# A change to a kernel

A Trainium2 kernel in raw Bass. Each change is traced through the code before it is run; then its result is given, and at the end why.

## The inputs

From the reference program:

~~~python
kernel_name = 'mk_vit_tower_d1_tok_img1024_r4_3a5fec'
~~~

The reference program's inputs, by name, type and shape:

~~~text
x: float32 [32, 3, 96, 96]
L0_tok_W_lin: float32 [256, 768]
L0_tok_b_lin: float32 [256]
L0_tok_class_token: float32 [1, 1, 256]
L0_tok_position_embeddings: float32 [1, 37, 256]
L0_attn_Wq: float32 [256, 256]
L0_attn_Wk: float32 [256, 256]
L0_attn_Wv: float32 [256, 256]
L0_attn_Wc: float32 [256, 256]
L0_ffn_w1: float32 [1024, 256]
L0_ffn_conv_w: float32 [1024, 1, 3]
L0_ffn_conv_b: float32 [1024]
L0_ffn_w2: float32 [256, 1024]
~~~

## The kernel

This version passes the check below. Parts that the changes do not touch are left out, as marked.

~~~python
import concourse.bass as bass
from concourse import mybir
from contextlib import ExitStack
def vit_tower(nc: bass.Bass, x, w_lin, b_lin, cls, pos, wq, wk, wv, wc, w1, conv_w, conv_b, w2, out):
    fp32 = mybir.dt.float32
    fp32r = mybir.dt.float32r
    bf16 = mybir.dt.bfloat16
    ALU = mybir.AluOpType
    ACT = mybir.ActivationFunctionType
    AX = mybir.AxisListType
    P = 128
    B, C, H, W = x.shape
    D, F = w_lin.shape
    HID = w1.shape[0]
    PS = 16
    HP, WP = H // PS, W // PS
    L = HP * WP + 1
    KF = F // P
    KD = D // P
    KH = HID // P
    HB = 16
    NHALF = B // HB
    TI = P // L
    SIZES = [8, 9, 9, 6]
    assert sum(SIZES) == B
    G = len(SIZES)
    FIRST = [sum(SIZES[:g]) for g in range(G)]
    T = [n * L for n in SIZES]
    TILES = [[(i * L, min(TI, n - i) * L) for i in range(0, n, TI)] for n in SIZES]
    NT = [len(tiles) for tiles in TILES]
    DONE = [sum(NT[:g]) for g in range(G + 1)]
    TM, NTM = max(T), max(NT)
    R = TI * L
    EPS_LN, EPS_K, EPS_Q = 1e-5, 1e-6, 1e-5
    ROUND = 1.5 * 2.0 ** 23
    QMAX = 127.0
    BANK = 512
    NPAIR = 4
    BY_POOL = (1, 3)
    def tiles(name, g):
        return [(name + "01", g)] + [(name + "2", g)] * (NT[g] > 2)
    def step_uses(g):
        f, e = g - 1, g - 2
        up, down, nxt = f >= 0, e >= 0, g + 1 < G
        use = [("v", g)] + (tiles("f2_", g - 3) if g >= 3 else []) + [("q", g)]
        use += [("emb01", g + 1)] * (nxt and g > 0) + [("xqT", f)] * up + [("w2T",)] * (g == 1)
        use += [("scale", e)] * down + [("x", 1, k) for k in range(KF)] * (g == 0)
        use += [("emb2", g + 1)] * (nxt and NT[min(g + 1, G - 1)] > 2)
        use += [("w1T",)] * (g == 0) + [("f1", f, i) for i in range(KH // 2 - 1)] * up + tiles("wc", g)
        use += [("f1", f, KH // 2 - 1)] * up + (tiles("f2_", e) if g == G - 1 else [])
        return use + [("hnT", g + 1), ("k", g + 1)] * nxt
    ring = [("lin", 0), ("lin", 1)] + [("x", 0, k) for k in range(KF)]
    ring += tiles("emb", 0) + [("emb01", 1), ("wsum",), ("hnT", 0), ("k", 0)]
    ring += [u for g in range(G) for u in step_uses(g)]
    ring += [("xqT", G - 1)] + [("f1", G - 1, i) for i in range(KH // 2)]
    ring += [("scale", G - 2), ("scale", G - 1)] + tiles("f2_", G - 2) + tiles("f2_", G - 1)
    pair_of = {key: n % NPAIR for n, key in enumerate(ring)}
    before = {key: ring[n - NPAIR] for n, key in enumerate(ring) if n >= NPAIR}
    with ExitStack() as ctx:
        def sb(name, shape, dt=fp32):
            return ctx.enter_context(nc.sbuf_tensor(name, shape, dt))
        def channels(name, k, dt=fp32, at=None, pitch=None):
            flat = sb(name, [P, k * TM], dt)[:, :] if at is None else at.bitcast(dt)
            if pitch:
                return lambda g: flat[:, :k * pitch].rearrange("p (k t) -> p k t", k=k)[:, :, :T[g]]
            return lambda g: flat[:, :k * T[g]].rearrange("p (k t) -> p k t", k=k)
        def sem(name):
            return ctx.enter_context(nc.semaphore(name))
        x_flat = sb("x_flat", [P, C * PS * W])
        x_sb = x_flat[:HB * HP, :].rearrange("p (c m) -> p c m", c=C)
        x_r = sb("x_r", [HB * HP, C, WP, PS * PS])
        lin_sb = sb("lin_sb", [P, KD, F])
        linT = sb("linT", [P, KF, D])
        wq_sb, wk_sb, wv_sb, wc_sb = (sb(n, [P, KD, D]) for n in ("wq_sb", "wk_sb", "wv_sb", "wc_sb"))
        w1q = sb("w1q", [P, KH, D], bf16)
        w2q = sb("w2q", [P, KD, HID], bf16)
        w1T = sb("w1T", [P, KD, KH, P], fp32r)
        w2T = sb("w2T", [P, KH, D], bf16)
        cw_sb = sb("cw_sb", [P, KH, 3])
        cb_sb = sb("cb_sb", [P, KH])
        pos_sb = sb("pos_sb", [R, D])
        add_sb = sb("add_sb", [R, D])
        ident = sb("ident", [P, P])
# ... lines 84 to 127 left out
        even = [t + t % 2 for t in T]
        xq_parts = [sb(name, [P, KD * max(even)], fp32r) for name in ("xq_hi", "xq_lo")]
        hi_padded, lo_padded = (
            lambda g, flat=flat: flat[:, :KD * even[g]].rearrange("p (k t) -> p k t", k=KD) for flat in xq_parts)
        xq_hi, xq_lo = (lambda g, part=part: part(g)[:, :, :T[g]] for part in (hi_padded, lo_padded))
        y_flat = sb("y", [P, KH * TM])
        y = channels("y", KH, fp32, y_flat[:, :], TM)
        act_h = channels("act_h", KH, fp32, x_flat[:, 2 * KD * TM:(2 * KD + KH) * TM], TM)
        hmax = sb("hmax", [P, TM])
        hmax_a = kv_sb(SIZES.index(max(SIZES)))[:, 0, :]
        amax2 = sb("amax2", [R, NTM])
        amc2 = sb("amc2", [R, NTM])
        inv2 = sb("inv2", [R, NTM])
        step2 = sb("step2", [R, 2, NTM])
        s_rep = sb("s_rep", [R, NTM, P])
        s_row = sb("s_row", [P, TM])
        z_flat = sb("z", [P, KH * TM])
        z = channels("z", KH, fp32, z_flat[:, :], TM)
        w1_sb = z_flat[:, :KH * D]
# ... lines 147 to 150 left out
        act_of, z_of, q2_of = ([buf(g) for g in range(G - 1)] + [channels("", KH, dt, at)(G - 1)] for buf, dt, at in (
            (act_h, fp32, last[0]), (z, fp32, last[1]), (q2, bf16, last[2])))
        pairs = [ctx.enter_context(nc.psum_tensor(f"pair{i}", [P, 2, BANK], fp32)) for i in range(NPAIR)]
        def pair(key):
            return pairs[pair_of[key]]
# ... lines 156 to 174 left out
                             "amc1_ok", "inv1_ok", "fac1_ok"))
        qr_ok, xq_ok, hi_ok, lo_ok = (sem(n) for n in ("qr_ok", "xq_ok", "hi_ok", "lo_ok"))
        tap1_ok, tap0_ok, conv_ok, silu_ok, hmax_ok, am2_ok, amc2_ok, inv2_ok, step2_ok, rep_ok, row_ok = (
            sem(n) for n in ("tap1_ok", "tap0_ok", "conv_ok", "silu_ok", "hmax_ok", "am2_ok", "amc2_ok", "inv2_ok",
                             "step2_ok", "rep_ok", "row_ok"))
        z_ok, q2_ok, out_ok, mv_init = sem("z_ok"), sem("q2_ok"), sem("out_ok"), sem("mv_init")
        nm1_ok = sem("nm1_ok")
        xTv_ok = sem("xTv_ok")
        busy_ok = sem("busy_ok")
        tap2_ok, tap2_added, zv_ok, regrouped, gate_ok, hmaxh_ok, down_ok, last_ok = (
            sem(n) for n in (
            "tap2_ok", "tap2_added", "zv_ok", "regrouped", "gate_ok", "hmaxh_ok", "down_ok", "last_ok"))
        def roots1(g):
            return DONE[2] + g - 1
        def emptied(key):
            what, n = key[0], (key[1] if len(key) > 1 else 0)
            two, all_ = DONE[n] + min(2, NT[n]), DONE[n + 1]
            return {
                "lin": (lin_ok, n + 1), "x": (xT_ok, n * KF + key[-1] + 1 if what == "x" else 0),
                "emb01": (h1_ok, two), "emb2": (h1_ok, all_), "hnT": (hnT_ok, n + 1),
                "k": (k_ok, n + 1), "v": (kv_ok, n + 1), "q": (tq_ok, n + 1),
                "wc01": (h2_ok, two), "wc2": (h2_ok, all_), "xqT": (lo_ok, n + 1),
                "wsum": (wmean_d, 1), "w1T": (w1T_ok, 1), "w2T": (w2T_ok, 1),
                "f1": (conv_ok, n * (KH // 2) + key[-1] + 1 if what == "f1" else 0), "scale": (row_ok, n + 1),
                "f2_01": (down_ok, two), "f2_2": (down_ok, all_),
            }[what]
        def by_pool(f, i):
            return i in BY_POOL and (f, i) < (G - 2, 1)
        def own_taps(f, i):
            return 2 * sum(not by_pool(a, b) for a in range(f + 1) for b in range(KH // 2) if (a, b) < (f, i))
        def by_dve(f):
            return KH // 4 if f == G - 1 else 0
# ... lines 207 to 211 left out
        def _(sp):
            def load_x(half):
                for c in range(C):
                    if half >= 1:
                        sp.wait_ge(patches_ok, (half - 1) * C + c + 1)
                    sp.dma_start(x_sb[:, c, :], x_v[c, half * HB:(half + 1) * HB]).then_inc(x_in[half][c], 16)
            sp.dma_start(lin_sb[:, :, :], w_lin.rearrange("(k p) f -> p k f", p=P)).then_inc(lin_in, 16)
            load_x(0)
            for w_sb, w in ((wk_sb, wk), (wv_sb, wv), (wq_sb, wq)):
                sp.dma_start(w_sb[:, :, :], w.rearrange("(k p) e -> p k e", p=P)).then_inc(attn_w_in, 16)
            sp.dma_start(w1_sb[:, :], w1.rearrange("(p j) d -> p (j d)", j=KH)).then_inc(w1_in, 16)
            sp.dma_start(w2_sb[:, :].rearrange("p (k h) -> p k h", k=KD),
                         w2.rearrange("(k p) h -> p k h", p=P)).then_inc(w2_in, 16)
            sp.dma_start(wc_sb[:, :, :], wc.rearrange("(k p) e -> p k e", p=P)).then_inc(wc_in, 16)
            sp.dma_start(cw_sb[:, :, :], conv_w.rearrange("(p j) o k -> p j (o k)", j=KH)).then_inc(conv_in, 16)
            sp.dma_start(cb_sb[:, :], conv_b.rearrange("(p j) -> p j", j=KH)).then_inc(conv_in, 16)
# ... lines 228 to 243 left out
        def _(pool):
# ... lines 245 to 261 left out
            def inv_root_tile(g, j):
                pool.wait_ge(var1_ok, DONE[g] + j + 1)
                nc.gpsimd.tensor_tensor(rstd1[:, j:j + 1], var1[:, j:j + 1], minus_half[:R, j:j + 1],
                                        ALU.pow).then_inc(rstd1_ok, 1)
            def normalise_tile(g, j):
                n = TILES[g][j][1]
                pool.wait_ge(nm1_ok, 1)
                pool.wait_ge(rstd1_ok, DONE[g] + j + 1)
                nc.gpsimd.tensor_scalar(hn[:n, j, :], h1[:n, g % 2, j, :], nmean1[:n, j:j + 1], rstd1[:n, j:j + 1],
                                        ALU.add, ALU.mult).then_inc(hn_ok, 1)
            def inv_root(var, rstd, var_ok, rstd_ok, g):
                pool.wait_ge(var_ok, roots1(g) if var is var1 else g + 1)
                nc.gpsimd.tensor_tensor(rstd[:, :], var[:, :], minus_half[:R, :], ALU.pow).then_inc(rstd_ok, 1)
            def regroup(half):
                for c in range(C):
                    pool.wait_ge(x_in[half][c], 16)
                    pool.wait_ge(x_ps, (half - 1) * KF + (c + 1) * KF // C)
                    nc.gpsimd.tensor_scalar(x_r[:, c, :, :].rearrange("r w (p q) -> r w p q", q=PS),
                                            x_sb[:, c, :].rearrange("r (p w q) -> r w p q", p=PS, q=PS), 1.0, 1.0,
                                            ALU.mult, ALU.mult).then_inc(regrouped, 1)
            def normalise(g):
                if g >= 1:
                    pool.wait_ge(hnT_ps, g)
                pool.wait_ge(rstd1_ok, roots1(g))
                for j, (t0, n) in enumerate(TILES[g]):
                    nc.gpsimd.tensor_scalar(hn[:n, j, :], h1[:n, g % 2, j, :], nmean1[:n, j:j + 1],
                                            rstd1[:n, j:j + 1], ALU.add, ALU.mult).then_inc(hn_ok, 1)
            def centre(g):
                if g >= 1:
                    pool.wait_ge(qr_ok, DONE[g])
                pool.wait_ge(var2_ok, g + 1)
                for j, (t0, n) in enumerate(TILES[g]):
                    nc.gpsimd.tensor_scalar(cen[:n, j, :], h2[:n, g % 3, j, :], nmean2[:n, j:j + 1], 1.0, ALU.add,
                                            ALU.mult).then_inc(cen_ok, 1)
            def gate(g):
                pool.wait_ge(tq_ok, g + 1)
                nc.gpsimd.tensor_scalar(tq(g), tq(g), 1.0, 1.0, ALU.add, ALU.mult).then_inc(gate_ok, 1)
                pool.wait_ge(gate_ok, g + 1)
                pool.wait_ge(kvsum_ok, g + 1)
                if g >= 1:
                    pool.wait_ge(o_ok, g)
                nc.gpsimd.tensor_tensor(mix(g), kvsum(g), tq(g), ALU.mult).then_inc(mix_ok, 1)
            def round_tokens(g):
                if g >= 1:
                    pool.wait_ge(xqT_ps, g)
                pool.wait_ge(fac1_ok, g + 1)
                for j, (t0, n) in enumerate(TILES[g]):
                    pool.wait_ge(qr_ok, DONE[g] + j + 1)
                    nc.gpsimd.tensor_scalar(xq[:n, j, :], qr[:n, j, :], -ROUND, step1[:n, j:j + 1], ALU.add,
                                            ALU.mult).then_inc(xq_ok, 1)
            def add_last_tap(f, i):
                pool.wait_ge(conv_ok, f * (KH // 2) + i + 1)
                yv, uv = (t[:, 2 * i:2 * i + 2, :].rearrange("p k (i l) -> p k i l", l=L)[:, :, :, :L - 1]
                          for t in (y(f), act_of[f]))
                nc.gpsimd.tensor_tensor(yv, yv, uv, ALU.add).then_inc(tap2_added, 1)
            def add_residual(f):
                for j, (t0, n) in enumerate(TILES[f]):
                    pool.wait_ge(down_ok, DONE[f] + j + 1)
                    nc.gpsimd.tensor_tensor(o_sb[:n, f % 2, j, :], o_sb[:n, f % 2, j, :], h2[:n, f % 3, j, :],
                                            ALU.add).then_inc(out_ok, 1)
            def scale_hidden(f):
                pool.wait_ge(row_ok, f + 1)
                for i in range(by_dve(f), KH // 2):
                    if 1 <= f < G - 1:
                        pool.wait_ge(q2_ok, KH // 2 * (f - 1) + i + 1)
                    nc.gpsimd.tensor_tensor(z_of[f][:, 2 * i:2 * i + 2, :], act_of[f][:, 2 * i:2 * i + 2, :],
                                            s_row[:, :T[f]].unsqueeze(1).to_broadcast([P, 2, T[f]]),
                                            ALU.mult).then_inc(z_ok, 1)
            pool.wait_ge(small_ok, 1)
            for j in range(NT[0]):
# ... lines 332 to 364 left out
        def _(pe):
            def take(key):
                if key in before:
                    pe.wait_ge(*emptied(before[key]))
                    if before[key][0] == "x":
                        pe.wait_ge(xTv_ok, before[key][1] * KF + before[key][2] + 1)
                return pair(key)
            def keep_busy(ps, n):
                for _ in range(n):
                    nc.tensor.matmul(ps[:, 1, :2 * P], busy[:, :P], busy[:, :], start=True, stop=True)
# ... lines 375 to 387 left out
            def transpose_x(half):
                for k in range(KF):
                    c, f0 = k // 2, (k % 2) * P
                    ps = take(("x", half, k))
                    if half == 0 and k % 2 == 0:
                        keep_busy(ps, (18, 8, 12)[c])
                    pe.wait_ge(regrouped if half else patches_ok, c + 1)
                    n = HB * HP
                    for wp in range(WP):
                        at = (wp % 3) * n
                        last = nc.tensor.transpose(ps[:, wp // 3, at:at + n], x_r[:, c, wp, f0:f0 + P], ident[:n, :n])
                    last.then_inc(x_ps, 1)
            def embed(g, j):
                t0, n = TILES[g][j]
                ps = take(("emb01" if j == 0 else "emb2", g)) if j != 1 else pair(("emb01", g))
                if g == 0 and j == 0:
                    keep_busy(ps, 4)
                for copied in (xT_ok, xTv_ok):
                    pe.wait_ge(copied, KF * ((FIRST[g] + (t0 + n) // L - 1) // HB + 1))
                for k in range(KF):
                    last = nc.tensor.matmul(ps[:n, j % 2, :D], xT[:, k, FIRST[g] * L + t0:FIRST[g] * L + t0 + n], linT[:, k, :],
                                            start=(k == 0), stop=(k == KF - 1))
                last.then_inc(emb_ps, 1)
            def to_channels(g, key, src, src_ok, signal):
                ps = take((key, g))
                for j, (t0, n) in enumerate(TILES[g]):
                    pe.wait_ge(src_ok, DONE[g] + j + 1)
                    for d in range(KD):
                        last = nc.tensor.transpose(ps[:, d, t0:t0 + n], src[:n, j, d * P:(d + 1) * P], ident[:n, :n])
                last.then_inc(signal, 1)
            def project(g, key, w_sb, signal):
                ps = take((key, g))
                pe.wait_ge(hnT_ok, g + 1)
                for e in range(KD):
                    for d in range(KD):
                        last = nc.tensor.matmul(ps[:, e, :T[g]], w_sb[:, d, e * P:(e + 1) * P], hnT(g)[:, d, :],
                                                start=(d == 0), stop=(d == KD - 1))
                last.then_inc(signal, 1)
            def attn_out(g):
                pe.wait_ge(o_ok, g + 1)
                for j, (t0, n) in enumerate(TILES[g]):
                    if j != 1:
                        ps = take(("wc01" if j == 0 else "wc2", g))
                    for d in range(KD):
                        last = nc.tensor.matmul(ps[:n, j % 2, :D], o_t(g)[:, d, t0:t0 + n], wc_sb[:, d, :],
                                                start=(d == 0), stop=(d == KD - 1))
                    last.then_inc(wc_ps, 1)
            def ffn_up(f, i):
                if i == 0:
                    pe.wait_ge(lo_ok, f + 1)
                    pe.wait_ge(w1T_ok, 1)
                ps = take(("f1", f, i))
                for b in range(2):
                    n = 0
                    for part in (hi_padded, lo_padded):
                        for d in range(KD):
                            last = nc.tensor.matmul(ps[:, b, :even[f]], w1T[:, d, 2 * i + b, :], part(f)[:, d, :],
                                                    start=(n == 0), stop=(n == 2 * KD - 1))
                            n += 1
                last.then_inc(f1_ps, 1)
            def ffn_max(f):
                pe.wait_ge(hmax_ok, f + 1)
                ps = take(("scale", f))
                for j, (t0, n) in enumerate(TILES[f]):
                    last = nc.tensor.transpose(ps[:n, 0, j * P:(j + 1) * P], hmax[:, t0:t0 + n], ident[:, :])
                last.then_inc(max_ps, 1)
            def ffn_row(f):
                pe.wait_ge(rep_ok, f + 1)
                ps = pair(("scale", f))
                for j, (t0, n) in enumerate(TILES[f]):
                    last = nc.tensor.transpose(ps[:, 1, t0:t0 + n], s_rep[:n, j, :], ident[:n, :n])
                last.then_inc(row_ps, 1)
            def down_banks(f):
                ps = take(("f2_01", f))
                return list(zip([ps[:, 0], ps[:, 1]] + ([take(("f2_2", f))[:, 0]] if NT[f] > 2 else []), TILES[f]))
            def down_chunks(f, banks, k0, k1):
                for k in range(k0, k1):
                    pe.wait_ge(q2_ok, KH // 2 * f + k // 2 + 1)
                    for ps, (t0, n) in banks:
                        last = nc.tensor.matmul(ps[:n, :D], q2_of[f][:, k, t0:t0 + n], w2T[:, k, :],
                                                start=(k == 0), stop=(k == KH - 1))
                        if k == KH - 1:
                            last.then_inc(f2_ps, 1)
            def ffn_down(f):
                pe.wait_ge(w2T_ok, 1)
                ps = take(("f2_01", f))
                down_chunks(f, [(ps[:, j], tile) for j, tile in enumerate(TILES[f][:2])], 0, KH)
                if NT[f] > 2:
                    ps = take(("f2_2", f))
                    down_chunks(f, [(ps[:, 0], TILES[f][2])], 0, KH)
            def weight_sum():
                pe.wait_ge(wabs_ok, 2)
                pe.wait_ge(ones_ok, 1)
                ps = take(("wsum",))
                nc.tensor.matmul(ps[:, 0, 0:2], ones[:, :], wabs[:, :], start=True, stop=True).then_inc(wsum_ps, 1)
            def transpose_up_weights():
                pe.wait_ge(identb_ok, 1)
                pe.wait_ge(w1q_ok, 1)
                ps = take(("w1T",))[:, :, :].bitcast(bf16)
                for d in range(KD):
                    for k in range(KH):
                        last = nc.tensor.transpose(ps[:, d, k * P:(k + 1) * P], w1q[:, k, d * P:(d + 1) * P],
                                                   ident_b[:, :])
                last.then_inc(w1T_ps, 1)
            def transpose_down_weights():
                pe.wait_ge(w2q_ok, 1)
                ps = take(("w2T",))[:, :, :].bitcast(bf16)
                w2v = w2q[:, :, :].rearrange("p d (c k) -> p d k c", k=KH)
                for k in range(KH):
                    for d in range(KD):
                        at = (k % 4) * D + d * P
                        last = nc.tensor.transpose(ps[:, k // 4, at:at + P], w2v[:, d, k, :], ident_b[:, :])
                last.then_inc(w2T_ps, 1)
# ... lines 501 to 511 left out
            for g in range(G):
# ... lines 513 to 516 left out
                project(g, "q", wq_sb, q_ps)
                if 0 < g < G - 1:
                    embed(g + 1, 0)
                if f >= 0:
                    to_channels(f, "xqT", xq, xq_ok, xqT_ps)
                if 0 < g < G - 1:
                    embed(g + 1, 1)
                if g == 1:
                    transpose_down_weights()
                if e >= 0:
                    ffn_max(e)
                if g == 0:
                    transpose_x(1)
                if g + 1 < G and NT[g + 1] > 2:
                    embed(g + 1, 2)
                if e >= 0:
                    ffn_row(e)
                if f >= 0:
                    for i in range(KH // 2 - 1):
                        ffn_up(f, i)
                if g == 0:
                    transpose_up_weights()
                    pe.wait_ge(wc_in, 16)
                attn_out(g)
                if f >= 0:
                    ffn_up(f, KH // 2 - 1)
                if g == G - 1:
                    ffn_down(e)
                if g + 1 < G:
                    to_channels(g + 1, "hnT", hn, hn_ok, hnT_ps)
                    project(g + 1, "k", wk_sb, k_ps)
            to_channels(G - 1, "xqT", xq, xq_ok, xqT_ps)
            for i in range(KH // 2):
                ffn_up(G - 1, i)
            ffn_max(G - 2)
# ... lines 552 to 559 left out
        def _(act):
# ... lines 561 to 575 left out
            def collect_x(half):
                for k in range(KF):
                    act.wait_ge(x_ps, half * KF + k + 1)
                    n = HB * HP
                    dst = xT_v[:, k, half * HB:(half + 1) * HB, 1:].rearrange("p b (hp wp) -> p wp b hp", wp=WP)
                    nc.scalar.copy(dst[:, :3], pair(("x", half, k))[:, 0, :3 * n].rearrange(
                        "p (w b h) -> p w b h", w=3, b=HB)).then_inc(xT_ok, 1)
            def evacuate(key, ps_ready, count, dst, done):
                act.wait_ge(ps_ready, count)
                nc.scalar.copy(dst, pair(key)[:, :, :T[key[1]]]).then_inc(done, 1)
            def keys_exp(g):
                act.wait_ge(k_ps, g + 1)
                if g >= 1:
                    act.wait_ge(ksum_ok, g)
                nc.scalar.activation(k_sb(g), pair(("k", g))[:, :, :T[g]], ACT.Exp).then_inc(k_ok, 1)
            def query_tanh(g):
                act.wait_ge(q_ps, g + 1)
                if g >= 1:
                    act.wait_ge(o_ok, g)
                nc.scalar.activation(tq(g), pair(("q", g))[:, :, :T[g]], ACT.Tanh, scale=0.5).then_inc(tq_ok, 1)
            def scale_tokens(g):
                act.wait_ge(fac1_ok, g + 1)
                if g >= 1:
                    act.wait_ge(xq_ok, DONE[g])
                for j, (t0, n) in enumerate(TILES[g]):
                    nc.scalar.activation(qr[:n, j, :], cen[:n, j, :], ACT.Identity, bias=round_sb[:n, :],
                                         scale=fac1[:n, j:j + 1]).then_inc(qr_ok, 1)
            def conv_middle(f, i):
                act.wait_ge(f1_ps, f * (KH // 2) + i + 1)
                if f >= 1:
                    act.wait_ge(silu_ok, (f - 1) * (KH // 2) + i + 1)
                for b in range(2):
                    k = 2 * i + b
                    nc.scalar.activation(y(f)[:, k, :], pair(("f1", f, i))[:, b, :T[f]], ACT.Identity, bias=cb_sb[:, k:k + 1],
                                         scale=cw_sb[:, k, 1:2]).then_inc(tap1_ok, 1)
                if by_pool(f, i):
                    if f >= 1:
                        act.wait_ge(z_ok, (f - 1) * (KH // 2) + i + 1)
                        act.wait_ge(hmax_ok, f)
                    for b in range(2):
                        k = 2 * i + b
                        src = pair(("f1", f, i))[:, b, :T[f]].rearrange("p (i l) -> p i l", l=L)[:, :, 1:]
                        dst = act_of[f][:, k, :].rearrange("p (i l) -> p i l", l=L)[:, :, :L - 1]
                        nc.scalar.activation(dst, src, ACT.Copy, scale=cw_sb[:, k, 2:3]).then_inc(tap2_ok, 1)
            def silu(f, i):
                act.wait_ge(conv_ok, f * (KH // 2) + i + 1)
                if by_pool(f, i):
                    act.wait_ge(tap2_added, f * len(BY_POOL) + BY_POOL.index(i) + 1)
                if 1 <= f < G - 1:
                    act.wait_ge(z_ok, (f - 1) * (KH // 2) + i + 1)
                    act.wait_ge(hmax_ok, f)
                nc.scalar.activation(act_of[f][:, 2 * i:2 * i + 2, :], y(f)[:, 2 * i:2 * i + 2, :],
                                     ACT.Silu).then_inc(silu_ok, 1)
            def scale_down(f):
                act.wait_ge(step2_ok, f + 1)
                for j, (t0, n) in enumerate(TILES[f]):
                    act.wait_ge(f2_ps, DONE[f] + j + 1)
                    if f >= 2:
                        act.wait_ge(stored[f % 2], 32 * sum(NT[f % 2:f:2]))
                    ps = pair(("f2_01" if j < 2 else "f2_2", f))
                    nc.scalar.activation(o_sb[:n, f % 2, j, :], ps[:n, j % 2, :D], ACT.Copy,
                                         scale=step2[:n, f % 2, j:j + 1]).then_inc(down_ok, 1)
            def scale_row(f):
                act.wait_ge(inv2_ok, f + 1)
                nc.scalar.copy(s_rep[:, :, :], inv2[:, :].unsqueeze(2).to_broadcast([R, NTM, P])).then_inc(rep_ok, 1)
                act.wait_ge(row_ps, f + 1)
                if f >= 1:
                    act.wait_ge(z_ok, f * (KH // 2))
                nc.scalar.copy(s_row[:, :T[f]], pair(("scale", f))[:, 1, :T[f]]).then_inc(row_ok, 1)
            def weight_sums():
                magnitudes = h2_all[:, :, :, :].rearrange("p a b d -> p (a b d)")[:, :KH * D]
                for n, (w_sb, w_in) in enumerate(((w1_sb, w1_in), (w2_sb, w2_in))):
                    act.wait_ge(w_in, 16)
                    if n >= 1:
                        act.wait_ge(wabs_ok, n)
                    nc.scalar.activation(magnitudes, w_sb[:, :], ACT.Abs, accum_out=wabs[:, n:n + 1]).then_inc(wabs_ok, 1)
            def collect_hi(g):
                act.wait_ge(xqT_ps, g + 1)
                if g >= 1:
                    act.wait_ge(f1_ps, g * (KH // 2))
                nc.scalar.copy(xq_hi(g), pair(("xqT", g))[:, :, :T[g]]).then_inc(hi_ok, 1)
# ... lines 657 to 659 left out
            def keys(g):
                if g >= 1:
                    act.wait_ge(q_ps, g)
                evacuate(("hnT", g), hnT_ps, g + 1, hnT(g), hnT_ok)
                keys_exp(g)
# ... lines 665 to 667 left out
            nc.scalar.activation(w2_sb[:, :], w2_sb[:, :], ACT.Identity, bias=round_sb[:, :],
                                 scale=wscale[:, 1:2]).then_inc(w2r_d, 1)
            for g in range(G):
                f, e = g - 1, g - 2
# ... lines 672 to 674 left out
                if g == 0:
                    collect_x(1)
                    act.wait_ge(w1T_ps, 1)
                    nc.scalar.copy(w1T[:, :, :, :].rearrange("p d k c -> p d (k c)"),
                                   pair(("w1T",))[:, :, :].bitcast(bf16)).then_inc(w1T_ok, 1)
                if f >= 0:
                    collect_hi(f)
                if g == 1:
                    act.wait_ge(w2T_ps, 1)
                    nc.scalar.copy(w2T[:, :, :].rearrange("p (a b) d -> p a (b d)", a=2),
                                   pair(("w2T",))[:, :, :].bitcast(bf16)).then_inc(w2T_ok, 1)
                if e >= 0:
                    scale_row(e)
                if f >= 0:
                    for i in range(KH // 2):
                        conv_middle(f, i)
                        if g == G - 1 and i >= 1:
                            silu(f, i - 1)
                if g + 1 < G:
                    keys(g + 1)
                    if f >= 0:
                        for i in range(KH // 2):
                            silu(f, i)
                    if e >= 0:
                        scale_down(e)
            scale_tokens(G - 1)
# ... lines 701 to 715 left out
        def _(dve):
            def regroup(c):
                dve.wait_ge(x_in[0][c], 16)
                nc.vector.tensor_copy(x_r[:, c, :, :].rearrange("r w (p q) -> r w p q", q=PS),
                                      x_sb[:, c, :].rearrange("r (p w q) -> r w p q", p=PS, q=PS)).then_inc(
                                          patches_ok, 1)
            def collect_second_bank(half, k0, k1):
                n = HB * HP
                for k in range(k0, k1):
                    dve.wait_ge(x_ps, half * KF + k + 1)
                    dst = xT_v[:, k, half * HB:(half + 1) * HB, 1:].rearrange("p b (hp wp) -> p wp b hp", wp=WP)
                    nc.vector.tensor_copy(dst[:, 3:6], pair(("x", half, k))[:, 1, :3 * n].rearrange(
                        "p (w b h) -> p w b h", w=3, b=HB)).then_inc(xTv_ok, 1)
            def embed_add(g, j):
                    t0, n = TILES[g][j]
                    if g >= 2:
                        dve.wait_ge(h2_ok, DONE[g - 1])
                    dve.wait_ge(emb_ps, DONE[g] + j + 1)
                    ps = pair(("emb01" if j < 2 else "emb2", g))
                    nc.vector.tensor_tensor(h1[:n, g % 2, j, :], ps[:n, j % 2, :D], pos_sb[:n, :], ALU.add).then_inc(h1_ok, 1)
            def moments(g, src, src_ok, st, mvv, nmean, var, st_ok, mv_ok, var_ok):
                for j, (t0, n) in enumerate(TILES[g]):
                    dve.wait_ge(src_ok, DONE[g] + j + 1)
                    nc.vector.bn_stats(st[:n, j, :], src[:n, g % src.shape[1], j, :]).then_inc(st_ok, 1)
                for j, (t0, n) in enumerate(TILES[g]):
                    dve.wait_ge(st_ok, DONE[g] + j + 1)
                    nc.vector.bn_aggr(mvv[:n, j, :], st[:n, j, :]).then_inc(mv_ok, 1)
                dve.wait_ge(mv_ok, DONE[g + 1])
                nc.vector.tensor_scalar(nmean[:, :], mvv[:, :, 0], -1.0, None, ALU.mult)
                nc.vector.tensor_scalar(var[:, :], mvv[:, :, 1], EPS_LN, None, ALU.add).then_inc(var_ok, 1)
            def key_values(g):
                dve.wait_ge(v_ps, g + 1)
                dve.wait_ge(k_ok, g + 1)
                nc.vector.tensor_tensor(kv_sb(g), pair(("v", g))[:, :, :T[g]], k_sb(g), ALU.mult).then_inc(kv_ok, 1)
                first = k_sb(g).rearrange("p d (i l) -> p d i l", l=L)[:, :, :, 0]
                dve.wait_ge(kv_ok, g + 1)
                nc.vector.tensor_scalar(first, first, EPS_K, None, ALU.add).then_inc(keps_ok, 1)
            def running_sums(g):
                dve.wait_ge(start_ok, 1)
                dve.wait_ge(keps_ok, g + 1)
                nc.vector.tensor_tensor_scan(ksum(g).rearrange("p d t -> p (d t)"), image_start[:, :KD * T[g]],
                                             k_sb(g).rearrange("p d t -> p (d t)"), 0.0, ALU.mult,
                                             ALU.add).then_inc(ksum_ok, 1)
                nc.vector.tensor_tensor_scan(kvsum(g).rearrange("p d t -> p (d t)"), image_start[:, :KD * T[g]],
                                             kv_sb(g).rearrange("p d t -> p (d t)"), 0.0, ALU.mult,
                                             ALU.add).then_inc(kvsum_ok, 1)
            def keys_reciprocal(g, d):
                dve.wait_ge(ksum_ok, g + 1)
                nc.vector.reciprocal(krec(g)[:, d, :], ksum(g)[:, d, :]).then_inc(krec_ok, 1)
            def running_mean(g):
                dve.wait_ge(krec_ok, KD * (g + 1))
                dve.wait_ge(mix_ok, g + 1)
                if g >= 1:
                    dve.wait_ge(wc_ps, DONE[g])
                nc.vector.tensor_tensor(o_t(g), mix(g), krec(g), ALU.mult).then_inc(o_ok, 1)
            def residual(g):
                if g >= 3:
                    dve.wait_ge(out_ok, DONE[g - 2])
                for j, (t0, n) in enumerate(TILES[g]):
                    dve.wait_ge(wc_ps, DONE[g] + j + 1)
                    ps = pair(("wc01" if j < 2 else "wc2", g))
                    nc.vector.scalar_tensor_tensor(h2[:n, g % 3, j, :], ps[:n, j % 2, :D], 0.5, h1[:n, g % 2, j, :], ALU.mult,
                                                   ALU.add).then_inc(h2_ok, 1)
            def token_scales(g):
# ... lines 780 to 788 left out
                dve.wait_ge(am1_ok, g + 1)
                nc.vector.tensor_scalar(step1[:, :], amax1[:, :], EPS_Q, 1.0 / QMAX, ALU.max, ALU.mult).then_inc(amc1_ok, 1)
                dve.wait_ge(amc1_ok, g + 1)
                nc.vector.reciprocal(inv1[:, :], step1[:, :]).then_inc(inv1_ok, 1)
                dve.wait_ge(inv1_ok, g + 1)
                nc.vector.tensor_tensor(fac1[:, :], inv1[:, :], rstd2[:, :], ALU.mult)
                nc.vector.tensor_scalar(step1[:, :], step1[:, :], wmean[:R, 0:1], None, ALU.mult).then_inc(fac1_ok, 1)
            def collect_lo(g):
                dve.wait_ge(hi_ok, g + 1)
                nc.vector.tensor_tensor(xq_lo(g), pair(("xqT", g))[:, :, :T[g]], xq_hi(g).bitcast(fp32),
                                        ALU.subtract).then_inc(lo_ok, 1)
            def conv_sides(f, i):
                ps = pair(("f1", f, i))
                yv = y(f).rearrange("p k (i l) -> p k i l", l=L)
                if by_pool(f, i):
                    dve.wait_ge(tap2_ok, 2 * (f * len(BY_POOL) + BY_POOL.index(i) + 1))
                for b in range(2):
                    k, v = 2 * i + b, ps[:, b, :T[f]].rearrange("p (i l) -> p i l", l=L)
# ... lines 807 to 815 left out
                        dve.wait_ge(tap0_ok, done + b + 1)
                        last = nc.vector.scalar_tensor_tensor(yv[:, k, :, :L - 1], v[:, :, 1:], cw_sb[:, k, 2:3],
                                                              yv[:, k, :, :L - 1], ALU.mult, ALU.add)
                last.then_inc(conv_ok, 1)
            def largest(f, k0, k1, to):
                dve.wait_ge(silu_ok, f * (KH // 2) + k1 // 2)
                return nc.vector.tensor_reduce(to, act_of[f][:, k0:k1, :].rearrange("p k t -> p t k"), AX.X, ALU.max,
                                               apply_absolute_value=True)
            def hidden_max(f):
                if f >= 1:
                    dve.wait_ge(max_ps, f)
                largest(f, 0, KH, hmax[:, :T[f]]).then_inc(hmax_ok, 1)
            def hidden_max_first(f):
                largest(f, 0, KH // 2, hmax_a[:, :T[f]]).then_inc(hmaxh_ok, 1)
            def hidden_max_second(f):
                dve.wait_ge(max_ps, f)
                largest(f, KH // 2, KH, hmax[:, :T[f]]).then_inc(hmaxh_ok, 1)
                dve.wait_ge(hmaxh_ok, 2 * (f - G + 3))
                nc.vector.tensor_tensor(hmax[:, :T[f]], hmax[:, :T[f]], hmax_a[:, :T[f]], ALU.max).then_inc(hmax_ok, 1)
            def hidden_scales(f):
                dve.wait_ge(max_ps, f + 1)
                ps = pair(("scale", f))
                for j, (t0, n) in enumerate(TILES[f]):
                    last = nc.vector.tensor_reduce(amax2[:n, j:j + 1], ps[:n, 0, j * P:(j + 1) * P], AX.X, ALU.max)
                last.then_inc(am2_ok, 1)
                dve.wait_ge(am2_ok, f + 1)
                nc.vector.tensor_scalar(amc2[:, :], amax2[:, :], EPS_Q, 1.0 / QMAX, ALU.max, ALU.mult).then_inc(amc2_ok, 1)
                dve.wait_ge(amc2_ok, f + 1)
                nc.vector.reciprocal(inv2[:, :], amc2[:, :]).then_inc(inv2_ok, 1)
                nc.vector.tensor_scalar(step2[:, f % 2, :], amc2[:, :], wmean[:R, 1:2], None, ALU.mult).then_inc(step2_ok, 1)
            def quantise_hidden(f, i0=0, i1=KH // 2):
                for i in range(by_dve(f)):
                    dve.wait_ge(row_ok, f + 1)
                    nc.vector.tensor_tensor(z_of[f][:, 2 * i:2 * i + 2, :], act_of[f][:, 2 * i:2 * i + 2, :],
                                            s_row[:, :T[f]].unsqueeze(1).to_broadcast([P, 2, T[f]]),
                                            ALU.mult).then_inc(zv_ok, 1)
                for i in range(i0, i1):
                    if i < by_dve(f):
                        dve.wait_ge(zv_ok, i + 1)
                    else:
                        dve.wait_ge(z_ok, f * (KH // 2) + i + 1 - by_dve(f))
                    if 1 <= f < G - 1:
                        dve.wait_ge(f2_ps, DONE[f])
                    nc.vector.tensor_scalar(q2_of[f][:, 2 * i:2 * i + 2, :], z_of[f][:, 2 * i:2 * i + 2, :], ROUND, ROUND, ALU.add,
                                            ALU.subtract).then_inc(q2_ok, 1)
            def finish_last():
                f = G - 1
                dve.wait_ge(step2_ok, G)
                for j, (t0, n) in enumerate(TILES[f]):
                    dve.wait_ge(f2_ps, DONE[f] + j + 1)
                    if f >= 2:
                        dve.wait_ge(stored[f % 2], 32 * sum(NT[f % 2:f:2]))
                    ps = pair(("f2_01" if j < 2 else "f2_2", f))
                    nc.vector.scalar_tensor_tensor(o_sb[:n, f % 2, j, :], ps[:n, j % 2, :D], step2[:n, f % 2, j:j + 1],
                                                   h2[:n, f % 3, j, :], ALU.mult, ALU.add).then_inc(last_ok, 1)
            nc.vector.memset(busy[:, :], 1.0).then_inc(busy_ok, 1)
            regroup(0)
# ... lines 873 to 883 left out
            def first_moments(g):
                moments(g, h1, h1_ok, stats, mv, nmean1, var1, st1_ok, mv1_ok, var1_ok)
            def second_moments(g):
                moments(g, h2, h2_ok, stats2, mv2, nmean2, var2, st2_ok, mv2_ok, var2_ok)
            def round_up_weights():
                dve.wait_ge(wscale_ok, 1)
                nc.vector.tensor_scalar(w1_sb[:, :], w1_sb[:, :], wscale[:, 0:1], ROUND, ALU.mult,
                                        ALU.add).then_inc(w1r_d, 1)
                dve.wait_ge(w1r_d, 1)
                nc.vector.tensor_scalar(w1_sb[:, :], w1_sb[:, :], -ROUND, 1.0, ALU.add, ALU.min).then_inc(w1r_d, 1)
            def clip_up_weights():
                dve.wait_ge(w1r_d, 2)
                nc.vector.tensor_scalar(w1q[:, :, :].rearrange("p a b -> p (a b)"), w1_sb[:, :], -1.0, None,
                                        ALU.max).then_inc(w1q_ok, 1)
            def clip_down_weights():
                dve.wait_ge(w2r_d, 1)
                nc.vector.tensor_scalar(w2_sb[:, :], w2_sb[:, :], -ROUND, 1.0, ALU.add, ALU.min).then_inc(w2r_d, 1)
                dve.wait_ge(w2r_d, 2)
                nc.vector.tensor_scalar(w2q[:, :, :].rearrange("p a b -> p (a b)"), w2_sb[:, :], -1.0, None,
                                        ALU.max).then_inc(w2q_ok, 1)
            def tile_moments(g, j):
                n, done = TILES[g][j][1], DONE[g] + j + 1
                embed_add(g, j)
                dve.wait_ge(h1_ok, done)
                nc.vector.bn_stats(stats[:n, j, :], h1[:n, g % 2, j, :]).then_inc(st1_ok, 1)
                dve.wait_ge(st1_ok, done)
                nc.vector.bn_aggr(mv[:n, j, :], stats[:n, j, :]).then_inc(mv1_ok, 1)
                dve.wait_ge(mv1_ok, done)
                nc.vector.tensor_scalar(var1[:, j:j + 1], mv[:, j, 1:2], EPS_LN, None, ALU.add).then_inc(var1_ok, 1)
            def tile_normalise(g, j):
                n = TILES[g][j][1]
                if g >= 1:
                    dve.wait_ge(hnT_ps, g)
                dve.wait_ge(rstd1_ok, DONE[g] + j + 1)
                nc.vector.tensor_scalar(hn[:n, j, :], h1[:n, g % 2, j, :], mv[:n, j, 0:1], rstd1[:n, j:j + 1],
                                        ALU.subtract, ALU.mult).then_inc(hn_ok, 1)
# ... lines 920 to 924 left out
            nc.vector.tensor_scalar(wmean[:, :], pair(("wsum",))[:, 0, 0:2], 1.0 / (HID * D), 1e-5, ALU.mult,
                                    ALU.max).then_inc(wmean_d, 1)
            dve.wait_ge(wmean_d, 1)
            nc.vector.reciprocal(wscale[:, :], wmean[:, :]).then_inc(wscale_ok, 1)
# ... lines 929 to 933 left out
            for g in range(G):
                f, e = g - 1, g - 2
                if f >= 0:
                    token_scales(f)
                key_values(g)
                running_sums(g)
                if g == 0:
                    collect_second_bank(1, 0, KF)
                    clip_up_weights()
                if e >= 0:
                    hidden_max(e)
                keys_reciprocal(g, 0)
                if 0 < g < G - 1:
                    embed_add(g + 1, 0)
                if e >= 0:
                    hidden_scales(e)
                if f >= 0:
                    collect_lo(f)
                keys_reciprocal(g, 1)
                if 0 < g < G - 1:
                    embed_add(g + 1, 1)
                running_mean(g)
                if 0 < g < G - 1 and NT[g + 1] > 2:
                    embed_add(g + 1, 2)
                if 0 < g < G - 1:
                    first_moments(g + 1)
                if g == 0:
                    tile_moments(1, 2)
                    nc.vector.tensor_scalar(nmean1[:, 2:3], mv[:, 2, 0:1], -1.0, None, ALU.mult).then_inc(nm1_ok, 1)
                    clip_down_weights()
# ... lines 964 to 996 left out
_INS = ['x', 'L0_tok_W_lin', 'L0_tok_b_lin', 'L0_tok_class_token', 'L0_tok_position_embeddings', 'L0_attn_Wq',
        'L0_attn_Wk', 'L0_attn_Wv', 'L0_attn_Wc', 'L0_ffn_w1', 'L0_ffn_conv_w', 'L0_ffn_conv_b', 'L0_ffn_w2']
_OUTS = [((32, 37, 256), 'float32')]
def kernel(**inputs):
# ... lines 1001 to 1006 left out
    for name in _INS:
        a = _np.ascontiguousarray(inputs[name])
        arrays[f"in_{name}_dram"] = a
        args.append(nc.dram_tensor(f"in_{name}_dram", a.shape, _mybir.dt.from_np(a.dtype), kind="ExternalInput").ap())
    for i, (shape, dtype) in enumerate(_OUTS):
        dt = _mybir.dt.from_np(_np.dtype(dtype))
        args.append(nc.dram_tensor(f"out_{i}_dram", shape, dt, kind="ExternalOutput").ap())
# ... lines 1014 to 1018 left out
~~~

## The check

Each version is built for the chip and then run in the instruction-level simulator with its race detector on. The run must end, and the outputs must be finite and agree with the reference within bounds. A version can fail by a data race, a semaphore race, a deadlock, NaN or inf, wrong values, a read of memory that it has not written, or a refusal by the build. The simulator fills memory that was never written with NaN and refuses most reads of bytes that still belong to an earlier tile.

## Change 1, to the kernel above

~~~diff
--- before.py
+++ after.py
@@ -44,10 +44,10 @@
         up, down, nxt = f >= 0, e >= 0, g + 1 < G
         use = [("v", g)] + (tiles("f2_", g - 3) if g >= 3 else []) + [("q", g)]
         use += [("emb01", g + 1)] * (nxt and g > 0) + [("xqT", f)] * up + [("w2T",)] * (g == 1)
-        use += [("scale", e)] * down + [("x", 1, k) for k in range(KF)] * (g == 0)
+        use += [("f1", f, 0)] * up + [("scale", e)] * down + [("x", 1, k) for k in range(KF)] * (g == 0)
         use += [("emb2", g + 1)] * (nxt and NT[min(g + 1, G - 1)] > 2)
-        use += [("w1T",)] * (g == 0) + [("f1", f, i) for i in range(KH // 2 - 1)] * up + tiles("wc", g)
-        use += [("f1", f, KH // 2 - 1)] * up + (tiles("f2_", e) if g == G - 1 else [])
+        use += [("w1T",)] * (g == 0) + [("f1", f, 1)] * up + tiles("wc", g)
+        use += [("f1", f, i) for i in range(2, KH // 2)] * up + (tiles("f2_", e) if g == G - 1 else [])
         return use + [("hnT", g + 1), ("k", g + 1)] * nxt
     ring = [("lin", 0), ("lin", 1)] + [("x", 0, k) for k in range(KF)]
     ring += tiles("emb", 0) + [("emb01", 1), ("wsum",), ("hnT", 0), ("k", 0)]
@@ -71,6 +71,8 @@
         x_r = sb("x_r", [HB * HP, C, WP, PS * PS])
         lin_sb = sb("lin_sb", [P, KD, F])
         linT = sb("linT", [P, KF, D])
+        lin_flat = lin_sb[:, :, :].rearrange("p d f -> p (d f)")
+        tap2 = [lin_flat[:, n * 2 * TM:(n + 1) * 2 * TM].rearrange("p (b t) -> p b t", b=2) for n in range(len(BY_POOL))]
         wq_sb, wk_sb, wv_sb, wc_sb = (sb(n, [P, KD, D]) for n in ("wq_sb", "wk_sb", "wv_sb", "wc_sb"))
         w1q = sb("w1q", [P, KH, D], bf16)
         w2q = sb("w2q", [P, KD, HID], bf16)
@@ -134,6 +136,7 @@
         y = channels("y", KH, fp32, y_flat[:, :], TM)
         act_h = channels("act_h", KH, fp32, x_flat[:, 2 * KD * TM:(2 * KD + KH) * TM], TM)
         hmax = sb("hmax", [P, TM])
+        hpair = sb("hpair", [P, 2, TM])
         hmax_a = kv_sb(SIZES.index(max(SIZES)))[:, 0, :]
         amax2 = sb("amax2", [R, NTM])
         amc2 = sb("amc2", [R, NTM])
@@ -181,9 +184,9 @@
         nm1_ok = sem("nm1_ok")
         xTv_ok = sem("xTv_ok")
         busy_ok = sem("busy_ok")
-        tap2_ok, tap2_added, zv_ok, regrouped, gate_ok, hmaxh_ok, down_ok, last_ok = (
+        tap2_ok, tap2_added, zv_ok, regrouped, gate_ok, hmaxh_ok, hpair_ok, abs_ok, down_ok, last_ok = (
             sem(n) for n in (
-            "tap2_ok", "tap2_added", "zv_ok", "regrouped", "gate_ok", "hmaxh_ok", "down_ok", "last_ok"))
+            "tap2_ok", "tap2_added", "zv_ok", "regrouped", "gate_ok", "hmaxh_ok", "hpair_ok", "abs_ok", "down_ok", "last_ok"))
         def roots1(g):
             return DONE[2] + g - 1
         def emptied(key):
@@ -311,8 +314,8 @@
                                             ALU.mult).then_inc(xq_ok, 1)
             def add_last_tap(f, i):
                 pool.wait_ge(conv_ok, f * (KH // 2) + i + 1)
-                yv, uv = (t[:, 2 * i:2 * i + 2, :].rearrange("p k (i l) -> p k i l", l=L)[:, :, :, :L - 1]
-                          for t in (y(f), act_of[f]))
+                yv, uv = (t.rearrange("p k (i l) -> p k i l", l=L)[:, :, :, :L - 1]
+                          for t in (y(f)[:, 2 * i:2 * i + 2, :], tap2[BY_POOL.index(i)][:, :, :T[f]]))
                 nc.gpsimd.tensor_tensor(yv, yv, uv, ALU.add).then_inc(tap2_added, 1)
             def add_residual(f):
                 for j, (t0, n) in enumerate(TILES[f]):
@@ -523,6 +526,8 @@
                     embed(g + 1, 1)
                 if g == 1:
                     transpose_down_weights()
+                if f >= 0:
+                    ffn_up(f, 0)
                 if e >= 0:
                     ffn_max(e)
                 if g == 0:
@@ -532,14 +537,14 @@
                 if e >= 0:
                     ffn_row(e)
                 if f >= 0:
-                    for i in range(KH // 2 - 1):
-                        ffn_up(f, i)
+                    ffn_up(f, 1)
                 if g == 0:
                     transpose_up_weights()
                     pe.wait_ge(wc_in, 16)
                 attn_out(g)
                 if f >= 0:
-                    ffn_up(f, KH // 2 - 1)
+                    for i in range(2, KH // 2):
+                        ffn_up(f, i)
                 if g == G - 1:
                     ffn_down(e)
                 if g + 1 < G:
@@ -610,12 +615,11 @@
                                          scale=cw_sb[:, k, 1:2]).then_inc(tap1_ok, 1)
                 if by_pool(f, i):
                     if f >= 1:
-                        act.wait_ge(z_ok, (f - 1) * (KH // 2) + i + 1)
-                        act.wait_ge(hmax_ok, f)
+                        act.wait_ge(tap2_added, (f - 1) * len(BY_POOL) + BY_POOL.index(i) + 1)
                     for b in range(2):
                         k = 2 * i + b
                         src = pair(("f1", f, i))[:, b, :T[f]].rearrange("p (i l) -> p i l", l=L)[:, :, 1:]
-                        dst = act_of[f][:, k, :].rearrange("p (i l) -> p i l", l=L)[:, :, :L - 1]
+                        dst = tap2[BY_POOL.index(i)][:, b, :T[f]].rearrange("p (i l) -> p i l", l=L)[:, :, :L - 1]
                         nc.scalar.activation(dst, src, ACT.Copy, scale=cw_sb[:, k, 2:3]).then_inc(tap2_ok, 1)
             def silu(f, i):
                 act.wait_ge(conv_ok, f * (KH // 2) + i + 1)
@@ -626,6 +630,13 @@
                     act.wait_ge(hmax_ok, f)
                 nc.scalar.activation(act_of[f][:, 2 * i:2 * i + 2, :], y(f)[:, 2 * i:2 * i + 2, :],
                                      ACT.Silu).then_inc(silu_ok, 1)
+            def magnitudes(f):
+                for i in range(KH // 2):
+                    act.wait_ge(silu_ok, f * (KH // 2) + i + 1)
+                    if f >= 1:
+                        act.wait_ge(q2_ok, KH // 2 * (f - 1) + i + 1)
+                    nc.scalar.activation(z_of[f][:, 2 * i:2 * i + 2, :], act_of[f][:, 2 * i:2 * i + 2, :],
+                                         ACT.Abs).then_inc(abs_ok, 1)
             def scale_down(f):
                 act.wait_ge(step2_ok, f + 1)
                 for j, (t0, n) in enumerate(TILES[f]):
@@ -684,10 +695,12 @@
                     nc.scalar.copy(w2T[:, :, :].rearrange("p (a b) d -> p a (b d)", a=2),
                                    pair(("w2T",))[:, :, :].bitcast(bf16)).then_inc(w2T_ok, 1)
                 if e >= 0:
-                    scale_row(e)
+                    magnitudes(e)
                 if f >= 0:
                     for i in range(KH // 2):
                         conv_middle(f, i)
+                        if e >= 0 and i == 0:
+                            scale_row(e)
                         if g == G - 1 and i >= 1:
                             silu(f, i - 1)
                 if g + 1 < G:
@@ -822,9 +835,20 @@
                 return nc.vector.tensor_reduce(to, act_of[f][:, k0:k1, :].rearrange("p k t -> p t k"), AX.X, ALU.max,
                                                apply_absolute_value=True)
             def hidden_max(f):
+                m = hpair[:, :, :T[f]]
+                for i in range(1, KH // 2):
+                    if i == 1 and f >= 1:
+                        dve.wait_ge(hmax_ok, f)
+                    dve.wait_ge(abs_ok, f * (KH // 2) + i + 1)
+                    if i > 1:
+                        dve.wait_ge(hpair_ok, f * (KH // 2 - 1) + i - 1)
+                    nc.vector.tensor_tensor(m, z_of[f][:, 0:2, :] if i == 1 else m, z_of[f][:, 2 * i:2 * i + 2, :],
+                                            ALU.max).then_inc(hpair_ok, 1)
                 if f >= 1:
                     dve.wait_ge(max_ps, f)
-                largest(f, 0, KH, hmax[:, :T[f]]).then_inc(hmax_ok, 1)
+                dve.wait_ge(hpair_ok, (f + 1) * (KH // 2 - 1))
+                nc.vector.tensor_tensor(hmax[:, :T[f]], hpair[:, 0, :T[f]], hpair[:, 1, :T[f]],
+                                        ALU.max).then_inc(hmax_ok, 1)
             def hidden_max_first(f):
                 largest(f, 0, KH // 2, hmax_a[:, :T[f]]).then_inc(hmaxh_ok, 1)
             def hidden_max_second(f):
@@ -940,18 +964,18 @@
                 if g == 0:
                     collect_second_bank(1, 0, KF)
                     clip_up_weights()
-                if e >= 0:
-                    hidden_max(e)
                 keys_reciprocal(g, 0)
                 if 0 < g < G - 1:
                     embed_add(g + 1, 0)
+                if f >= 0:
+                    collect_lo(f)
+                if 0 < g < G - 1:
+                    embed_add(g + 1, 1)
+                if e >= 0:
+                    hidden_max(e)
+                keys_reciprocal(g, 1)
                 if e >= 0:
                     hidden_scales(e)
-                if f >= 0:
-                    collect_lo(f)
-                keys_reciprocal(g, 1)
-                if 0 < g < G - 1:
-                    embed_add(g + 1, 1)
                 running_mean(g)
                 if 0 < g < G - 1 and NT[g + 1] > 2:
                     embed_add(g + 1, 2)
~~~

### Trace

1. The hunks, in order.
 - `step_uses`: `("f1", f, 0)` moves before `("scale", e)`. `("f1", f, 1)` stays before `wc`, and `f1` 2 and 3 follow `wc`.
 - `tap2`: two views of `lin_sb`, `[P, 2, TM]` each.
 - `hpair`: new SBUF, `[P, 2, TM]` fp32. New semaphores `hpair_ok` and `abs_ok`.
 - `add_last_tap`: the addend is read from `tap2`, not `act_of`.
 - PE: `ffn_up(f, 0)` before `ffn_max`, 1 after `ffn_row`, 2 and 3 after `attn_out`.
 - `conv_middle`: destination `tap2`. The waits on `z_ok` and `hmax_ok` become one on `tap2_added`.
 - ACT: new `magnitudes` writes `z_of`; `scale_row(e)` comes after `conv_middle(f, 0)`.
 - DVE: `hidden_max` is a chain of max ops. `collect_lo` and `embed_add(g+1, 1)` precede it, and `keys_reciprocal(g, 1)` follows it.

2. Sizes. The output gives L=37, D=256. Six patches a side and F=768 give KF=6, KD=2. The `w1T` bank view fits KH=8. T=[296,333,333,222], NT=[3,3,3,2], DONE=[0,3,6,9,11]. `by_pool` holds for f=0,1 with i=1,3 only, since `(f, i) < (2, 1)`.

3. Does `tap2` fit, and is `lin_sb` free? It needs 2·2·333=1332 of 1536 elements. It is first written in `conv_middle(0, 1)`, after `f1_ps` ≥ 2. PE issues those matmuls long after the linear transposes, and the Trainium skill's TensorE page says matmuls complete in program order. transpose_lin and any alias in the omitted allocations are not printed. The printed lines give `lin_sb` no later user.

4. Is `tap2` ordered between engines? ACT writes it and increments `tap2_ok` twice per pair. `conv_sides` waits `2 * (f * 2 + index + 1)`, then increments `conv_ok`; Pool waits on `conv_ok`, so write precedes read. For reuse, f=1 i=1 waits `tap2_added` ≥ 1 and i=3 waits ≥ 2, the f=0 adds of the same slots. Both read and write use columns `[:L-1]` of each image, so no unwritten gap is read. The Pool operands are all SBUF fp32.

5. The removed waits protected `act_of`. `silu(f, i)` still waits `z_ok` and `hmax_ok` for 1 ≤ f < 3 before overwriting it. `hmax_ok` ≥ f now implies every Abs of f-1 finished, through `abs_ok`, so the new reader is covered too.

6. Who owns `z_of` when `magnitudes` writes?
 - f=0: `z_flat` held `w1_sb`, last read by `clip_up_weights`. `w1q_ok` → PE → `w1T_ps`, which ACT waited on at g=0. Closed.
 - f=1, run at g=3: `q2_ok` ≥ i+1 says DVE consumed z pair i of f=0. `quantise_hidden(0)` is in omitted lines, but `ffn_down(0)` sits between v and q at g=3 in the ring and needs those increments before `collect_lo(2)` can run. So it must come in DVE's step 2.
 - Afterwards Pool overwrites z after `row_ok`, which follows `inv2_ok`, `max_ps`, `hmax_ok` and all `hpair_ok`. The DVE reads are finished.

7. The max chain. f=0: i=1 waits `abs_ok` ≥ 2, covering pairs 0 and 1, and writes `hpair`. i=2 waits abs 3, `hpair_ok` 1; i=3 waits 4 and 2; the final op waits 3. f=1: `hmax_ok` ≥ 1, abs 6, then `hpair_ok` 4 and 5, final 6. Each f adds exactly 3 and 4. `hpair` is fully written over `:T[f]` before reading. Replacing `hmax` still waits `max_ps` ≥ f. Max of absolute values over eight channels is the same number. Are f=2,3 left without Abs? `hidden_max_second` waits `2 * (f - G + 3)`, i.e. 2 and 4, so f=2 and f=3 use the first/second form, which still reads `act_of`.

8. Ring against PE order. g=1: v, q, emb01(2), xqT0, w2T, f1₀, emb2(2), f1₁, wc01, wc2, f1₂, f1₃, hnT2, k2. g=2: v, q, emb01(3), xqT1, f1₀, scale0, f1₁, wc01, wc2, f1₂, f1₃, hnT3, k3. g=3: v, f2_01(0), f2_2(0), q, xqT2, f1₀, scale1, f1₁, wc01, f1₂, f1₃, f2_01(1), f2_2(1). The PE calls that are printed take pairs in this order.

9. New deadlock at g=1? emb2(2) reuses emb01(2): `h1_ok` ≥ 8, from `embed_add(2, 1)`, which precedes anything on DVE waiting for later PE work. f1₀ needs tq; f1₁ needs `lo_ok`. wc2 needs `conv_ok` 1, while `residual(1)` needs wc2. The old ring had wc2 at index 10 and f1₀ at 6, the same dependency, so the omitted DVE order must already serve conv 0 before that residual wait. f1₂ needs emb2, read by `embed_add(2, 2)` after `running_mean`, which needs only `mix`. f1₃ needs conv 1. hnT2 and k2 need `h2_ok`.

10. At g=2, `ffn_up(1, 0)` waits `lo_ok` ≥ 2. DVE now runs `collect_lo(1)` before `hidden_max(0)`, so PE reaches `ffn_max(0)`. f1₁ reuses emb01(3), `h1_ok` ≥ 11, also before `hidden_max`. ACT: `collect_hi(1)`, Abs of f=0, `conv_middle(1, 0)`, then `scale_row(0)`. PE `ffn_row` needs `rep_ok` only, and `ffn_up(1, 1)` comes after it. f1₂ needs `row_ok` 1. No cycle; Pool's `mix` is not an input of `row_ok`.

11. At g=3, f1₀ needs `down_ok` 2, scale1 needs 3. `scale_down(0)` ends ACT's step 2, and PE issued `ffn_down(0)` before. v3 needs `conv_ok` 7, from step 2. f1₂ needs conv(2,0), f1₃ needs `row_ok` 2, f2_01(1) needs `conv_ok` 10, f2_2(1) needs `h2_ok` 11. `silu(2, 0)` needs `z_ok` 5, after `scale_row(1)`, which already ran. `attn_out(3)` needs none of conv 2, and every conv call on DVE lies after the printed `running_mean`. The tail's xqT3 needs `conv_ok` 11. Closed.

12. PSUM banks. `emptied` names the last reader in each new pairing: scale ends with `row_ok`, after DVE's `am2` read; xqT with `lo_ok`, after `hi_ok`. Inside a scale pair PE writes bank 1 only after `rep_ok`, when DVE has finished bank 0. The interior of `conv_sides` is partly omitted but unchanged.

13. Space. `hpair` adds 2·333·4=2664 bytes. Omitted allocations prevent a total; `tap2` adds none.

14. Weighing. No printed line breaks. The riskiest new access is ACT's Abs write into `z_of[1]`, closed by `act.wait_ge(q2_ok, KH // 2 * (f - 1) + i + 1)`. Remaining doubts are the unseen DVE/Pool order, hidden users of `lin_sb`, and space for `hpair`. The forecast is a pass.

Verdict before the run: it passes the check (chance of passing: 83 in 100).

### Result

The version passed the check.

## Why change 1 passed

A near version deadlocked:

~~~text
DeadlockException: Deadlock detected!
simulate(): machine quiescent with 20 timeline(s) still parked — deadlock:
  core 0 I-1256: parked on SemWait { wait: SyncWait { sync_type: semaphore, id: 148, ant_name: Some("f1_ps"), wait_mode: sem_ge_imm, wait_value: Some(5), wait_reg: None }, receive_overhead_ns: 4 }
  core 0 I-1763: parked on SemWait { wait: SyncWait { sync_type: semaphore, id: 185, ant_name: Some("tap1_ok"), wait_mode: sem_ge_imm, wait_value: Some(9), wait_reg: None }, receive_overhead_ns: 7 }
[cut]
~~~

From that version to this one:

~~~diff
--- before.py
+++ after.py
@@ -45,8 +45,8 @@
         use = [("v", g)] + (tiles("f2_", g - 3) if g >= 3 else []) + [("q", g)]
         use += [("emb01", g + 1)] * (nxt and g > 0) + [("xqT", f)] * up + [("w2T",)] * (g == 1)
-        use += [("scale", e)] * down + [("x", 1, k) for k in range(KF)] * (g == 0)
+        use += [("f1", f, 0)] * up + [("scale", e)] * down + [("x", 1, k) for k in range(KF)] * (g == 0)
         use += [("emb2", g + 1)] * (nxt and NT[min(g + 1, G - 1)] > 2)
-        use += [("w1T",)] * (g == 0) + [("f1", f, i) for i in range(KH // 2 - 1)] * up + tiles("wc", g)
-        use += [("f1", f, KH // 2 - 1)] * up + (tiles("f2_", e) if g == G - 1 else [])
+        use += [("w1T",)] * (g == 0) + [("f1", f, 1)] * up + tiles("wc", g)
+        use += [("f1", f, i) for i in range(2, KH // 2)] * up + (tiles("f2_", e) if g == G - 1 else [])
         return use + [("hnT", g + 1), ("k", g + 1)] * nxt
     ring = [("lin", 0), ("lin", 1)] + [("x", 0, k) for k in range(KF)]
@@ -527,4 +527,6 @@
                 if g == 1:
                     transpose_down_weights()
+                if f >= 0:
+                    ffn_up(f, 0)
                 if e >= 0:
                     ffn_max(e)
@@ -536,6 +538,5 @@
                     ffn_row(e)
                 if f >= 0:
-                    for i in range(KH // 2 - 1):
-                        ffn_up(f, i)
+                    ffn_up(f, 1)
                 if g == 0:
                     transpose_up_weights()
@@ -543,5 +544,6 @@
                 attn_out(g)
                 if f >= 0:
-                    ffn_up(f, KH // 2 - 1)
+                    for i in range(2, KH // 2):
+                        ffn_up(f, i)
                 if g == G - 1:
                     ffn_down(e)
@@ -968,4 +970,6 @@
                 if f >= 0:
                     collect_lo(f)
+                if 0 < g < G - 1:
+                    embed_add(g + 1, 1)
                 if e >= 0:
                     hidden_max(e)
@@ -973,6 +977,4 @@
                 if e >= 0:
                     hidden_scales(e)
-                if 0 < g < G - 1:
-                    embed_add(g + 1, 1)
                 running_mean(g)
                 if 0 < g < G - 1 and NT[g + 1] > 2:
~~~

The place most likely to break is step g=2, where ACT now runs `conv_middle(1, 0)` before `scale_row(0)`. The first waits `f1_ps` ≥ 1·4+0+1 = 5. The second increments `rep_ok`, which PE awaits in `ffn_row(0)` through `pe.wait_ge(rep_ok, f + 1)`.

In the near version PE issued every `ffn_up(1, i)` after `ffn_row(0)`. PE therefore waited for `rep_ok` 1 before it could raise `f1_ps` to 5. ACT waited for `f1_ps` 5 before it could reach the copy that raises `rep_ok`. The message prints the wait on `f1_ps` 5. It also prints one on `tap1_ok` 9, which is 2·4+1: the first increment from `conv_middle(1, 0)`, stuck behind the same cycle. PE's own wait is not in the visible part of the message, so its place at `ffn_row(0)` is likely, derived from the code.

The passing version puts `ffn_up(f, 0)` before `ffn_max(e)` and moves `("f1", f, 0)` before `("scale", e)` in the ring, so the pairs still match. That matmul group needs `lo_ok` 2, and `collect_lo(1)` precedes `hidden_max(0)` on DVE. The rule comes from the code: each engine's program meets its waits in order, and these must form no cycle.

On a chip. No chip run of this version is shown, and a pass in the simulator leaves that open.

The trace in hindsight. The forecast was right. Step 10 decided it: it traced `collect_lo(1)`, `ffn_up(1, 0)`, `conv_middle(1, 0)`, `scale_row(0)` and `ffn_row(0)` and found no cycle, which is the ordering the near version lacked. Steps 8, 9 and 11 recount correctly against the ring. No step that the forecast rests on is false. Step 9 is loose where it says that `running_mean` needs only `mix`: the code also waits on `krec_ok` and, at g=1, on `wc_ps` ≥ 3, which the step before has already supplied.

The result settles for the simulator the open doubts of steps 3, 13 and 14: later users of `lin_sb`, space for `hpair`, and the unseen DVE and Pool order. Step 6 placed `quantise_hidden(0)`, whose call is in left-out lines, by inference from the ring, step 9 inferred the left-out DVE order around conv 0, and step 12 relied on the partly left-out `conv_sides`.

To carry over. When one engine's producer of a handshake is moved behind a wait on another engine, check that the other engine issues the awaited work before it waits for that handshake, and that the PSUM ring order moves with it.
